# A change to a kernel

A Trainium2 kernel in raw Bass. Each change is traced through the code before it is run; then its result is given, and at the end why.

## The inputs

From the reference program:

~~~python
kernel_name = 'mk_decoder_postln_d1_seqx_r8_bbb4d6'
~~~

The reference program's inputs, by name, type and shape:

~~~text
x: float32 [16, 128, 128]
ctx_1024: float32 [16, 128, 128]
L0_attn_ln_gamma: float32 [128]
L0_attn_ln_beta: float32 [128]
L0_attn_w_qkv: float32 [128, 3072]
L0_attn_w_out: float32 [1024, 128]
L0_attn_b_out: float32 [128]
L0_ffn_gate_w: float32 [128, 8]
L0_ffn_gate_b: float32 [8]
L0_ffn_w1: float32 [8, 128, 512]
L0_ffn_b1: float32 [8, 512]
L0_ffn_w2: float32 [8, 512, 128]
L0_ffn_b2: float32 [8, 128]
L0_ffn_ln_g: float32 [128]
L0_ffn_ln_b: float32 [128]
~~~

## The kernel

This version passes the check below. Parts that the changes do not touch are left out, as marked.

~~~python
import math
from contextlib import ExitStack
import concourse.bass as bass
from concourse import mybir
F32 = mybir.dt.float32
F32R = mybir.dt.float32r
U32 = mybir.dt.uint32
I32 = mybir.dt.int32
ALU = mybir.AluOpType
ACT = mybir.ActivationFunctionType
AX = mybir.AxisListType
B, N, D = 16, 128, 128
H, HD = 16, 64
PAIRS = H // 2
QUADS = H // 4
E, F = 8, 512
# ... lines 17 to 24 left out
SLOTS = 128
GROUPS = [(0, 10), (10, B)]
# ... lines 27 to 29 left out
TOKENS = [N * (n1 - n0) for n0, n1 in GROUPS]
TILES = [(2 * T - E) // SLOTS + E for T in TOKENS]
FIRST = [0, TILES[0]]
ALL_TILES = sum(TILES)
STRIDE = [2048, 1024]
ROWS = [E * S for S in STRIDE]
TAKEN = ALL_TILES * SLOTS
# ... lines 37 to 42 left out
WIDE = 2
SETS = [(n, n + WIDE) for n in range(0, B, WIDE)]
FIRST_SETS = GROUPS[0][1] // WIDE
Z_RING = 3
PAD = 8
def head_of(t, j):
    return 4 * (t // 2) + j, t % 2
def made(count, most):
# ... lines 51 to 58 left out
def turns(iteration):
    for b in range(-3, B + 3):
        iteration(Turn(b))
def after(eng, sem, count):
    if count > 0:
        eng.wait_ge(sem, count)
def decoder_kernel(nc, x, ctx_kv, ln_gamma, ln_beta, w_qkv, w_out, b_out, gate_w, gate_b,
                   w1, b1, w2, b2, ffn_g, ffn_b, rope, masks, route, ctx_t, out):
    with ExitStack() as stack:
        def sb(name, shape, dt=F32):
            return stack.enter_context(nc.sbuf_tensor(name, shape, dt))
        def sem(name):
            return stack.enter_context(nc.semaphore(name))
        x_slots = [nc.dram_tensor(f"x_slots_{g}", (ROWS[g], W), F32, kind="Internal").ap() for g in range(2)]
        y_tokens = nc.dram_tensor("y_tokens", (TAKEN + 2 * B * N, D), F32, kind="Internal").ap()
        ps = stack.enter_context(nc.psum_tensor("ps", [128, 8, 512], F32))
        proj_ps = [ps[:, 0, :], ps[:, 1, :]]
        turn_ps = ps[:, 2, :]
        score_ps = [ps[:, 3, :], ps[:, 4, :]]
        probsT_ps = ps[:, 5, :]
        pv_ps = ps[:, 6, :]
        small_ps = ps[:, 7, 0:N]
        logits_ps = ps[:, 7, N:N + E]
        rank_ps = ps[:, 7, 256:320]
        count_ps = ps[:, 7, 384:384 + E]
        h_ps = [ps[:, 0, 0:256], ps[:, 1, 0:256]]
        oe_ps = [ps[:, 3, 0:D], ps[:, 5, 0:D]]
        xt_ps = ps[:, 4, 0:SLOTS]
        mix_ps = [ps[:, 2, 0:WIDE * D], ps[:, 6, 0:WIDE * D], ps[:, 7, 0:WIDE * D]]
        ident = sb("ident", [128, 128])
        cmask = sb("cmask", [128, 128])
        earlier = sb("earlier", [128, 128])
        ones = sb("ones", [128, 128])
        routes = sb("routes", [128, ROUTE_COLS])
        iota8 = routes[:, 0:E]
        first_row = [routes[:, E:2 * E], routes[:, 2 * E:3 * E]]
        fills = routes[0:1, 24:36]
        upto = routes[0:1, 36:100].rearrange("p (e o) -> p e o", e=E)
        tile_no = routes[0:1, 100:131]
        tile_row = routes[0:1, 131:162]
        token_row = routes[:, 162:162 + B]
        taken_row = routes[:, 162 + B:162 + B + ALL_TILES]
        ropes = sb("ropes", [128, 2, 2, HD])
        vec_rows = sb("vec_rows", [2 + E * FT, 128])
        vec_cols = sb("vec_cols", [128, 2 + E * FT])
        gamma, beta = vec_cols[:, 0:1], vec_cols[:, 1:2]
        bout_bc = sb("bout_bc", [128, D])
        gateb_bc = sb("gateb_bc", [128, E])
        ffng_bc = sb("ffng_bc", [128, D])
        ffnb_bc = sb("ffnb_bc", [128, D])
        gatew = sb("gatew", [128, E])
        b2_bc = sb("b2_bc", [128, E * D])
        half = sb("half", [128, 1])
        euler = sb("euler", [128, 1])
        hold = sb("hold", [128, 1])
        table = sb("table", [128, 1])
        zeros = sb("zeros", [128, max(FULL) * W])
# ... lines 116 to 122 left out
        ctxT_in = sb("ctxT_in", [128, 2, N])
        xc = sb("xc", [128, 2, D])
        xn_f = sb("xn_f", [128, 2, N])
        xn_hi = sb("xn_hi", [128, 2, N], F32R)
        xn_lo = sb("xn_lo", [128, 2, N], F32R)
# ... lines 128 to 130 left out
        qT = sb("qT", [128, 2, 2, PAIRS, N])
        kT = sb("kT", [128, 2, PAIRS, N])
        v_sb = sb("v_sb", [128, 2, H * HD])
        probs = sb("probs", [128, QUADS, 4, N])
# ... lines 135 to 137 left out
        probsT = sb("probsT", [128, 2, 4, N])
        diag = probs[:, 0:3, :, :].rearrange("p q (n j) t -> p (q n) j t", j=2)
        headsT = sb("headsT", [128, 2, PAIRS, N])
        y1 = sb("y1", [128, D])
        x1 = sb("x1", [128, 2, D])
        x1T = sb("x1T", [128, N])
        cdots = sb("cdots", [128, N])
        cprobs = sb("cprobs", [128, N])
        cprobsT = sb("cprobsT", [128, N])
# ... lines 147 to 149 left out
        x2T = sb("x2T", [128, 2, N])
# ... lines 151 to 168 left out
        tile_e = sb("tile_e", [1, 31])
        tile_s = sb("tile_s", [1, 31])
        tile_r = sb("tile_r", [1, 31])
        expert_of = [sb(f"expert_of_{g}", [1, TILES[g]], I32) for g in range(2)]
        row_of = [sb(f"row_of_{g}", [1, TILES[g]], I32) for g in range(2)]
        x_in = sb("x_in", [128, RING, W])
        w1_in = sb("w1_in", [128, W_RING, F])
        xT = sb("xT", [128, 3, SLOTS])
        g_sb = sb("g_sb", [128, 2, FT, SLOTS])
        y_out = sb("y_out", [128, Y_RING, D])
        y_to = sb("y_to", [128, Y_RING, 1], U32)
        y_pair = sb("y_pair", [128, B, 2, D])
        z, z1, z2 = (sb(name, [128, Z_RING, WIDE, D]) for name in ("z", "z1", "z2"))
        res = y_pair[:, :, 0, :]
        shift_3 = sb("shift_3", [128, Z_RING * WIDE])
        class Norm:
            def __init__(self, name, tiles=1):
                self.stats = sb(name + "_stats", [128, tiles, 6])
                self.mv = sb(name + "_mv", [128, tiles, 2])
                self.veps = sb(name + "_veps", [128, tiles])
                self.rstd = sb(name + "_rstd", [128, tiles])
                self.s_stats = sem(name + "_stats_made")
                self.s_mv = sem(name + "_moments_made")
                self.s_veps = sem(name + "_veps_made")
# ... lines 193 to 202 stand in the diff
                for t in range(k):
                    dve.bn_aggr(self.mv[:, at + t, :], self.stats[:, at + t, :]).then_inc(self.s_mv, 1)
                dve.wait_ge(self.s_mv, self.tiles_done)
                dve.tensor_scalar(self.veps[:, at:at + k], self.mv[:, at:at + k, 1], EPS, None,
                                  ALU.add).then_inc(self.s_veps, 1)
            def root(self, pool, n, k=1, at=0):
                pool.wait_ge(self.s_veps, n)
                pool.tensor_tensor(self.rstd[:, at:at + k], self.veps[:, at:at + k], half[:, :].to_broadcast([128, k]),
                                   ALU.pow).then_inc(self.s_rstd, 1)
            def deviation(self, act, n, k, at):
                act.wait_ge(self.s_veps, n)
                act.activation(self.veps[:, at:at + k], self.veps[:, at:at + k], ACT.Sqrt).then_inc(self.s_dev, 1)
            def invert(self, dve, n, k, at):
                dve.wait_ge(self.s_dev, n)
                dve.reciprocal(self.rstd[:, at:at + k], self.veps[:, at:at + k]).then_inc(self.s_rstd, 1)
        norm_x, norm_1, norm_2 = Norm("norm_x"), Norm("norm_1"), Norm("norm_2")
        norm_f, norm_3 = Norm("norm_f", Z_RING * WIDE), Norm("norm_3", Z_RING * WIDE)
        s_x = [sem("x_first_loaded"), sem("x_rest_loaded")]
        s_first = sem("ident_and_vectors_loaded")
        s_rope = sem("rope_tables_loaded")
        s_bout = sem("b_out_loaded")
        s_const = sem("other_consts_loaded")
        s_wqkv = [sem(f"wqkv_chunk_{c}_loaded") for c in range(6)]
        s_ctx = [sem("ctx_even_loaded"), sem("ctx_odd_loaded")]
# ... lines 227 to 268 left out
        s_rot = sem("rot_made")
        s_probs = sem("probs_normalised")
        s_biased = sem("x_biased")
        s_xn_lo = sem("xn_lo_made")
        s_logits = sem("logits_made")
        s_logits_sb = sem("logits_copied")
        s_top = sem("largest_found")
        s_where = sem("largest_experts_found")
        s_diff = sem("logit_difference_made")
        s_gexp = sem("gate_exp_made")
        s_gsteps = [sem(f"gating_{g}_steps_done") for g in range(2)]
        s_choice = sem("choice_steps_done")
        s_summed = sem("earlier_batches_summed")
        s_rank = sem("ranks_made")
        s_rsteps = sem("row_steps_done")
        s_rows = sem("rows_made")
        s_tsteps = [sem(f"tile_list_{g}_steps_done") for g in range(2)]
        s_tiles = sem("tile_list_made")
        s_scattered = [sem(f"x2_scattered_{c}") for c in range(len(ROUTED))]
        s_x_in = [sem(f"tile_x_loaded_{n}") for n in range(RING)]
        s_w1_in = [sem(f"tile_w1_loaded_{n}") for n in range(W_RING)]
        s_xt = sem("tile_x_transposed")
        s_xt_sb = sem("tile_xT_copied")
        s_h = sem("tile_hidden_made")
        s_gelu = sem("tile_gelu_made")
# ... lines 294 to 300 stand in the diff
        s_mixed_pe = sem("last_experts_mixed")
        s_shift_3 = sem("last_shift_made")
        s_res_act = sem("final_normalised_by_ScalarE")
        s_shifted = sem("residual_shifted")
        s_z = sem("ffn_scaled")
        s_y3 = sem("ffn_residual_added")
        s_res = sem("final_normalised")
        s_out = sem("out_stored")
        block = stack.enter_context(nc.Block())
        def bcast(v):
            return v.rearrange("(a n) -> a n", a=1).to_broadcast([128, v.shape[0]])
        def group_of(u):
            g = 0 if u < TILES[0] else 1
            return g, u - FIRST[g]
        @block.sync
        def _(sp):
            x_t = x.rearrange("b p d -> p b d")
            sp.dma_start(x_all[:, 0:2, 0:D], x_t[:, 0:2, :]).then_inc(s_x[0], 16)
            for c, col in enumerate(CHUNKS):
                sp.dma_start(wqkv_in[c], w_qkv[:, col:col + CHUNK]).then_inc(s_wqkv[c], 16)
                if c == 1:
                    sp.dma_start(ropes[:, :, :, :], rope).then_inc(s_rope, 16)
            sp.dma_start(bout_bc[:, :], bcast(b_out)).then_inc(s_bout, 16)
            sp.dma_start(x_all[:, 2:B, 0:D], x_t[:, 2:B, :]).then_inc(s_x[1], 16)
            others = [(wout[:, :, :], w_out.rearrange("(t p) d -> p t d", p=128)),
# ... lines 326 to 329 left out
            for dst, src in others:
                sp.dma_start(dst, src).then_inc(s_const, 16)
            def clear(g, lo, per):
                dst = x_slots[g][lo:lo + 128 * per].rearrange("(p r) d -> p (r d)", p=128)
                sp.dma_start(dst, zeros[:, 0:per * W]).then_inc(s_cleared[g], 16)
# ... lines 335 to 337 left out
            def load_ctx(n):
                after(sp, s_cross, n - 1)
                sp.dma_start(ctx_in[:, n % 2, :], ctx_kv[n]).then_inc(s_ctx[n % 2], 16)
                sp.dma_start(ctxT_in[:, n % 2, :], ctx_t[n]).then_inc(s_ctx[n % 2], 16)
            def iteration(t):
                b = t.b
                if b == -1:
                    sp.wait_ge(s_zeros, 1)
# ... lines 346 to 350 left out
                    clear_group(1, range(E))
                    clear(1, ROWS[1] - SLOTS, 1)
                if b == 2:
                    sp.wait_ge(s_wqkv_lo[0], len(VECTOR_LOWS))
                    sp.wait_ge(s_wqkv_lo[1], len(POOL_LOWS))
                    sp.dma_start(w2_sb[:, :].rearrange("p (k d) -> p k d", d=D),
                                 w2.rearrange("e (f p) d -> p (e f) d", p=128)).then_inc(s_w2, 16)
                if t.has(-1) and b < B:
                    load_ctx(b - 1)
            turns(iteration)
            def load(u):
                g, t = group_of(u)
                n = u % RING
                row = sp.value_load(row_of[g][0:1, t:t + 1]).with_bounds(min_val=0, max_val=ROWS[g] - SLOTS)
                e = sp.value_load(expert_of[g][0:1, t:t + 1]).with_bounds(min_val=0, max_val=E - 1)
                after(sp, s_xt, u - RING + 1)
                after(sp, s_y, u - RING + 1)
                sp.dma_start(x_in[:, n, :], x_slots[g][bass.ds(row, SLOTS), :]).then_inc(s_x_in[n], 16)
                after(sp, s_h, 2 * (u - W_RING) + 2)
                sp.dma_start(w1_in[:, u % W_RING, :], w1.rearrange("e d f -> (e d) f")[bass.ds(e * D, D), :]
                             ).then_inc(s_w1_in[u % W_RING], 16)
            def scattered(tiles):
                for n in range(Y_RING):
                    sp.wait_ge(s_y_out[n], 16 * len(range(n, tiles, Y_RING)))
            def pair(k):
# ... lines 376 to 381 stand in the diff
                    sp.wait_ge(s_res_act, k - FIRST_SETS + 1)
                else:
                    sp.wait_ge(s_res, min(k, FIRST_SETS) + 1)
                sp.dma_start(out[n0:n1].rearrange("b p d -> p b d"), res[:, n0:n1, :]).then_inc(s_out, 16)
            sp.wait_ge(s_tiles, 1)
            for c in range(3):
                sp.wait_ge(s_scattered[c], SCATTERED[c])
            for u in range(LEAD):
                load(u)
            load_ctx(B - 1)
            for u in range(LEAD, ALL_TILES):
                if u == FIRST[1]:
                    sp.wait_ge(s_tiles, 2)
                    for c in (3, 4):
                        sp.wait_ge(s_scattered[c], SCATTERED[c])
                load(u)
                if u == PAIRS_AFTER:
                    scattered(TILES[0])
                if PAIRS_AFTER <= u < PAIRS_AFTER + FIRST_SETS:
                    pair(u - PAIRS_AFTER)
# ... lines 402 to 409 stand in the diff
        @block.scalar
        def _(act):
            for dst, src in [(ident[:, :], masks[0]), (vec_rows[0:1, :], ln_gamma.rearrange("(a n) -> a n", a=1)),
                             (vec_rows[1:2, :], ln_beta.rearrange("(a n) -> a n", a=1)),
                             (vec_rows[2:2 + E * FT, :], b1.rearrange("e (f p) -> (e f) p", p=128))]:
                act.dma_start(dst, src).then_inc(s_first, 16)
            def wqkv_high(c):
                act.wait_ge(s_wqkv[c], 16)
                act.activation(wqkv_hi[:, c, :], wqkv_in[c], ACT.Copy).then_inc(s_wqkv_hi, 1)
            wqkv_high(0)
            wqkv_high(1)
            act.wait_ge(s_vec, 1)
            def turned_copy(u):
                act.wait_ge(s_xt, u + 1)
                act.activation(xT[:, u % 3, :], xt_ps, ACT.Copy).then_inc(s_xt_sb, 1)
            def gelu(u, which, e):
                act.wait_ge(s_h, 2 * u + which + 1)
                for j in range(2):
                    f = 2 * which + j
                    ins = act.activation(g_sb[:, u % 2, f, :], h_ps[which][:, j * SLOTS:(j + 1) * SLOTS], ACT.Gelu,
                                         bias=vec_cols[:, bass.ds(e * FT + (2 + f), 1)])
                ins.then_inc(s_gelu, 1)
            def begin():
                turned_copy(0)
# ... lines 434 to 454 left out
            def exps(b, t):
                act.wait_ge(s_negmax, 4 * b + t + 1)
                after(act, s_probsT, 4 * (b - 1) + t + 1)
                for h in range(4):
                    e = act.activation(probs[:, t, h, :], score_ps[t % 2][:, h * N:(h + 1) * N], ACT.Exp,
# ... lines 460 to 479 left out
            def iteration(t):
# ... lines 481 to 496 left out
                if t.has(-2):
                    act.activation(x1T[:, :], turn_ps[:, 0:N], ACT.Copy).then_inc(s_x1T_sb, 1)
                if t.has(2):
                    after(act, s_proj, 6 * (b + 1))
                    for xn in (xn_f, xn_hi):
                        act.activation(xn[:, t.ring(2), :], turn_ps[:, 2 * N:3 * N], ACT.Identity, bias=beta,
# ... lines 503 to 519 left out
                if t.has(-3):
                    act.wait_ge(s_x2T, b - 2)
                    act.activation(x2T[:, t.ring(-3), :], turn_ps[:, 0:N], ACT.Copy).then_inc(s_x2T_sb, 1)
# ... lines 523 to 529 left out
                if t.has(-2):
                    act.wait_ge(s_cprobsT, b - 1)
                    act.activation(cprobsT[:, :], turn_ps[:, 0:N], ACT.Copy).then_inc(s_cprobsT_sb, 1)
# ... lines 533 to 540 left out
            def gate_first(k):
                n0, n1 = SETS[k]
                act.wait_ge(s_gsteps[0 if k < FIRST_SETS else 1], 3)
                act.wait_ge(s_paired[k], 16)
                after(act, s_z, k - Z_RING + 1)
                for n in range(n0, n1):
                    ins = act.activation(z[:, k % Z_RING, n - n0, :], y_pair[:, n, 0, :], ACT.Copy,
                                         scale=pair_g[:, 2, n:n + 1])
                ins.then_inc(s_gated, 1)
            def last_norm(k):
                n0, n1 = SETS[k]
                at = k % Z_RING * WIDE
                act.wait_ge(s_shift_3, k - FIRST_SETS + 1)
                for i in range(WIDE):
                    ins = act.activation(res[:, n0 + i, :], z2[:, k % Z_RING, i, :], ACT.Identity,
                                         bias=shift_3[:, at + i:at + i + 1], scale=norm_3.rstd[:, at + i:at + i + 1])
                ins.then_inc(s_res_act, 1)
            for u in range(EARLY_TILES, ALL_TILES):
                tile(u)
                if DIAGONALS_FROM <= u < DIAGONALS_FROM + B - GROUPS[1][0]:
                    n = GROUPS[1][0] + u - DIAGONALS_FROM
                    act.wait_ge(s_gsteps[1], 3)
                    act.wait_ge(s_probsT, 4 * B)
                    act.activation(diag[:, n - GROUPS[1][0], 0, :], ident[:, :], ACT.Copy,
                                   scale=pair_g[:, 2, n:n + 1]).then_inc(s_diag[0], 1)
# ... lines 566 to 571 stand in the diff
            for k in range(FIRST_SETS, len(SETS)):
                norm_3.deviation(act, k + 1, WIDE, k % Z_RING * WIDE)
                if FIRST_SETS < k:
                    last_norm(k - 1)
        @block.gpsimd
        def _(pool):
            pool.memset(qT[HD:128, :, 0, :, :], 0.0)
            pool.memset(qT[0:HD, :, 1, :, :], 0.0).then_inc(s_blank, 1)
            pool.wait_ge(s_blank, 1)
            pool.wait_ge(s_half, 1)
            def wqkv_low(c):
                pool.wait_ge(s_wqkv_hi, c + 1)
                pool.tensor_tensor(wqkv_lo[:, c, :], wqkv_in[c], wqkv_hi[:, c, :],
                                   ALU.subtract).then_inc(s_wqkv_lo[1], 1)
            def gate_exp(g):
                pool.wait_ge(s_diff, g + 1)
                n0, n1 = GROUPS[g]
                pool.tensor_tensor(pair_g[:, 1, n0:n1], euler[:, :].to_broadcast([128, n1 - n0]), pair_g[:, 0, n0:n1],
                                   ALU.pow).then_inc(s_gexp, 1)
            def scatter(c, n, j):
                g = GROUP_OF[c]
                pool.wait_ge(s_rows, c + 1)
                pool.wait_ge(s_cleared[g], CLEARED)
                pool.indirect_dma_start(out=x_slots[g], out_offset=bass.IndirectOffsetOnAxis(ap=rows[:, j, n:n + 1], axis=0),
                                        in_=x_all[:, n, :], in_offset=None).then_inc(s_scattered[c], 16)
# ... lines 597 to 604 left out
            def normalise(b, t):
                pool.wait_ge(s_rden, 4 * b + t + 1)
                pool.tensor_tensor(probs[:, t, :, :], probs[:, t, :, :],
                                   rden[:, t, :].unsqueeze(2).to_broadcast([128, 4, N]),
# ... lines 609 to 614 left out
            def send(u):
                n = u % Y_RING
                pool.wait_ge(s_y, u + 1)
                pool.indirect_dma_start(out=y_tokens, out_offset=bass.IndirectOffsetOnAxis(ap=y_to[:, n, :], axis=0),
# ... lines 619 to 629 left out
            def iteration(t):
# ... lines 631 to 633 left out
                if t.has(-3):
                    norm_2.root(pool, b - 2)
# ... lines 636 to 652 left out
                if t.has(3):
                    norm_x.root(pool, b + 4)
# ... lines 655 to 658 left out
                if t.has(-1):
                    norm_1.root(pool, b)
# ... lines 661 to 668 left out
                    pool.wait_ge(s_xc, b + 3)
                    pool.tensor_tensor(x_all[:, b + 2, 0:D], x_all[:, b + 2, 0:D], bout_bc[:, :], ALU.add).then_inc(s_biased, 1)
                drain(b, 3)
            turns(iteration)
            for u in range(EARLY_TILES, ALL_TILES):
                send(u)
                if LATE + 2 <= u < LATE + 2 + B - ROUTED[4][0]:
                    n = ROUTED[4][0] + u - LATE - 2
                    scatter(4, n, 0)
                    scatter(4, n, 1)
                if u == LATE + 6:
                    gate_exp(1)
                if DIAGONALS_FROM <= u < DIAGONALS_FROM + B - GROUPS[1][0]:
                    n = GROUPS[1][0] + u - DIAGONALS_FROM
                    pool.wait_ge(s_gsteps[1], 3)
                    pool.wait_ge(s_probsT, 4 * B)
                    pool.tensor_scalar(diag[:, n - GROUPS[1][0], 1, :], ident[:, :], pair_g[:, 3, n:n + 1], None,
                                       ALU.mult).then_inc(s_diag[1], 1)
                if u == SHIFT_AT:
                    shift(3)
                if u == SHIFT_AT + 2:
                    shift(4)
                for k in MIX_AT:
                    if u == MIX_AT[k] + 1:
# ... lines 693 to 698 stand in the diff
            dve.memset(half[:, :], -0.5).then_inc(s_half, 1)
            dve.memset(zeros[:, :], 0.0).then_inc(s_zeros, 1)
            dve.memset(ones[:, :], 1.0)
            for buf in sums:
                dve.memset(buf[:, 0:PAD, :], 0.0)
            def rope_products(b, c):
                dve.wait_ge(s_proj, 6 * b + c + 1)
                after(dve, s_rot, 4 * b + c - 1)
                p = proj_ps[c % 2].rearrange("p (h j) -> p h j", j=HD)
                for kind, dst in ((COS, rope_cos), (SIN, rope_sin)):
                    table = ropes[:, c % 2, kind, :].unsqueeze(1).to_broadcast([128, CHUNK // HD, HD])
                    ins = dve.tensor_tensor(dst[:, c % 2, :].rearrange("p (h j) -> p h j", j=HD), p, table, ALU.mult)
                ins.then_inc(s_roped, 1)
            def row_max(b, t):
                dve.wait_ge(s_scores, 4 * b + t + 1)
                dve.tensor_reduce(negmax[:, t, :], score_ps[t % 2].rearrange("p (h k) -> p h k", h=4), AX.X,
                                  ALU.max, negate=True).then_inc(s_negmax, 1)
            def recip(b, t):
                dve.wait_ge(s_exp, 4 * b + t + 1)
                dve.reciprocal(rden[:, t, :], den[:, t, :]).then_inc(s_rden, 1)
            def heads_copy(b, r, o):
                dve.wait_ge(s_pv, 2 * b + o + 1)
                dve.tensor_copy(headsT[:, r, 4 * o:4 * o + 4, :].rearrange("p a b -> p (a b)"),
                                pv_ps).then_inc(s_heads, 1)
            def normed(norm, n, dst, src):
                dve.wait_ge(norm.s_rstd, n)
                return dve.tensor_scalar(dst, src, norm.mv[:, 0, 0:1], norm.rstd[:, 0:1], ALU.subtract, ALU.mult)
# ... lines 726 to 741 left out
            def add_marks(c):
                n0, n1 = ROUTED[c]
                k = n1 - n0
                at, count, steps = SUMS[c]
# ... lines 746 to 748 left out
                if at > PAD:
                    dve.wait_ge(s_choice, CHOICE[c - 1] + 2 + SUMS[c - 1][2])
                    dve.tensor_copy(sums[0][:, PAD, :], carried[:, :])
                dve.tensor_tensor(sums[0][:, at:at + k, :], hot[:, 0, n0:n1, :], hot[:, 1, n0:n1, :],
                                  ALU.add).then_inc(s_choice, 1)
            def sum_step(c, step):
                at, count, steps = SUMS[c]
                src, dst = sums[step % 2], sums[(step + 1) % 2]
                lo, hi, back = PAD, PAD + count, 1 << step
                dve.wait_ge(s_choice, CHOICE[c] + 2 + step)
                ins = dve.tensor_tensor(dst[:, lo:hi, :], src[:, lo:hi, :], src[:, lo - back:hi - back, :], ALU.add)
                ins.then_inc(s_choice if step < steps - 1 else s_summed, 1)
            def carry_sum(c):
                at, count, steps = SUMS[c]
# ... lines 763 to 818 left out
            def gate_difference(g):
                n0, n1 = GROUPS[g]
                dve.wait_ge(s_top, n1)
                dve.tensor_tensor(pair_g[:, 0, n0:n1], top[:, n0:n1, 1], top[:, n0:n1, 0], ALU.subtract).then_inc(s_diff, 1)
            def gate_pair(g):
                n0, n1 = GROUPS[g]
# ... lines 825 to 874 left out
            def iteration(t):
# ... lines 876 to 880 left out
                if t.has(-3):
# ... lines 882 to 886 left out
                    norm_2.moments(dve, [y2[:, :]])
# ... lines 888 to 918 left out
                if t.has(3):
                    dve.wait_ge(s_x[0 if b + 3 < 2 else 1], 16)
                    norm_x.moments(dve, [x_all[:, b + 3, 0:D]])
# ... lines 922 to 925 left out
                if t.has(-1):
# ... lines 927 to 930 left out
                    norm_1.moments(dve, [y1[:, :]])
# ... lines 932 to 944 left out
                if t.has(-3):
                    logits_copy(b - 3)
                drain(b, 3)
                if b == -3:
                    dve.wait_ge(s_vecT, 1)
                    dve.tensor_copy(vec_cols[:, :], probsT_ps[:, 0:2 + E * FT]).then_inc(s_vec, 1)
                    wqkv_low(VECTOR_LOWS[0])
                if b == -2:
                    for c in VECTOR_LOWS[1:]:
                        wqkv_low(c)
                    dve.wait_ge(s_rope, 16)
                if b == 0:
                    dve.wait_ge(s_const, CONSTS)
            turns(iteration)
            def mix(k):
                n0, n1 = SETS[k]
                dve.wait_ge(s_gated, k + 1)
                for n in range(n0, n1):
                    cell = z[:, k % Z_RING, n - n0, :]
                    ins = dve.scalar_tensor_tensor(cell, y_pair[:, n, 1, :], pair_g[:, 3, n:n + 1], cell, ALU.mult, ALU.add)
                ins.then_inc(s_mixed, 1)
            def centre(k):
                at = k % Z_RING * WIDE
                if k < FIRST_SETS:
# ... lines 969 to 977 stand in the diff
                ins.then_inc(s_z, 1)
            def add_residual(k):
                n0, n1 = SETS[k]
                at = k % Z_RING * WIDE
                dve.wait_ge(norm_f.s_rstd, k + 1)
                dve.wait_ge(s_shifted, 3 if k < FIRST_SETS else len(ROUTED))
                dve.wait_ge(s_z, k + 1)
                for i in range(WIDE):
                    ins = dve.scalar_tensor_tensor(z2[:, k % Z_RING, i, :], z1[:, k % Z_RING, i, :],
                                                   norm_f.rstd[:, at + i:at + i + 1], x_all[:, n0 + i, 0:D], ALU.mult, ALU.add)
                ins.then_inc(s_y3, 1)
                dve.wait_ge(s_y3, k + 1)
                norm_3.moments(dve, [z2[:, k % Z_RING, i, :] for i in range(WIDE)], at)
            def last_norm(k):
                n0, n1 = SETS[k]
                at = k % Z_RING * WIDE
                dve.wait_ge(norm_3.s_rstd, k + 1)
                for i in range(WIDE):
                    ins = dve.tensor_scalar(res[:, n0 + i, :], z2[:, k % Z_RING, i, :], norm_3.mv[:, at + i, 0:1],
                                            norm_3.rstd[:, at + i:at + i + 1], ALU.subtract, ALU.mult)
                ins.then_inc(s_res, 1)
            for u in range(EARLY_TILES, ALL_TILES):
                tile(u)
                if u == LATE:
# ... lines 1002 to 1009 left out
                    take_ranks(4)
                    pick_rows(4)
                    make_rows(4)
                if u == LATE + 3:
                    count_tiles(1)
                if u == LATE + 4:
                    place_tiles(1)
                if u == LATE + 5:
                    list_tiles(1)
                    gate_difference(1)
                if u == LATE + 14:
                    gate_pair(1)
                for k in MIX_AT:
                    if u == MIX_AT[k] + 3:
                        last_norm(k)
                    if u == MIX_AT[k]:
                        mix(k)
                    if u == MIX_AT[k] + 1:
                        centre(k)
                    if u == MIX_AT[k] + 2:
                        add_residual(k)
            def invert(norm, k):
                norm.invert(dve, k - FIRST_SETS + 1, WIDE, k % Z_RING * WIDE)
            def shift_of(k):
                at = k % Z_RING * WIDE
# ... lines 1035 to 1040 stand in the diff
            for k in range(FIRST_SETS, len(SETS)):
                invert(norm_f, k)
                add_residual(k)
                if FIRST_SETS < k:
                    invert(norm_3, k - 1)
                    shift_of(k - 1)
            k = len(SETS) - 1
            invert(norm_3, k)
            last_norm(k)
        @block.tensor
        def _(pe):
            pe.wait_ge(s_first, 16 * 4)
            pe.transpose(probsT_ps[:, 0:2 + E * FT], vec_rows[:, :], ident[0:2 + E * FT, 0:2 + E * FT]).then_inc(s_vecT, 1)
            def project(b, r, c):
                if c == 0:
                    pe.wait_ge(s_xn_lo, b + 1)
                if c < 2:
                    after(pe, s_v, 2 * b + c - 1)
                else:
                    pe.wait_ge(s_roped, 4 * b + c - 1)
                if b == 0:
                    engine = 0 if c in VECTOR_LOWS else 1
                    pe.wait_ge(s_wqkv_lo[engine], (VECTOR_LOWS, POOL_LOWS)[engine].index(c) + 1)
                pe.matmul(proj_ps[c % 2], xn_hi[:, r, :], wqkv_hi[:, c, :], start=True, stop=False)
                pe.matmul(proj_ps[c % 2], xn_hi[:, r, :], wqkv_lo[:, c, :], start=False, stop=False)
                pe.matmul(proj_ps[c % 2], xn_lo[:, r, :], wqkv_hi[:, c, :], start=False,
                          stop=True).then_inc(s_proj, 1)
            def turned_copied(b):
                after(pe, s_x1T_sb, made(b - 1, B))
                after(pe, s_xn, made(2 * (b + 3), 2 * B))
            def transpose_rot(b, c):
# ... lines 1072 to 1079 left out
                for p in range(4):
                    ins = pe.transpose(turn_ps[:, p * N:(p + 1) * N], rot[:, c % 2, p * 128:(p + 1) * 128], ident[:, :])
                ins.then_inc(s_rotT, 1)
            def turn_three(t):
                b = t.b
                after(pe, s_rotT_sb, made(4 * b + 4, 4 * B))
                after(pe, s_cprobsT_sb, made(b - 2, B))
                turned_copied(b - 1)
                if t.has(-2):
                    pe.wait_ge(s_x1, b - 1)
                    ins = pe.transpose(turn_ps[:, 0:N], x1[:, t.ring(-2), :], ident[:, :])
                if t.has(2):
                    pe.wait_ge(s_xc, b + 3)
                    ins = pe.transpose(turn_ps[:, 2 * N:3 * N], xc[:, t.ring(2), :], ident[:, :])
                ins.then_inc(s_turned, 1)
            def scores(b, r, t):
# ... lines 1096 to 1099 left out
                for j in range(4):
                    pair, side = head_of(t, j)
                    ins = pe.matmul(score_ps[t % 2][:, j * N:(j + 1) * N], qT[:, r, side, pair, :], kT[:, r, pair, :],
                                    start=True, stop=True)
                ins.then_inc(s_scores, 1)
            def transpose_probs(b, t):
                pe.wait_ge(s_probs, 4 * b + t + 1)
                after(pe, s_probsT_sb, 4 * b + t)
                for j in range(4):
                    ins = pe.transpose(probsT_ps[:, j * N:(j + 1) * N], probs[:, t, j, :], ident[:, :])
                ins.then_inc(s_probsT, 1)
            def values(b, r, o):
# ... lines 1112 to 1114 left out
                for j in range(8):
                    quad = 2 * o + j % 2
                    pair, side = head_of(quad, j // 2)
                    h = 2 * pair + side
                    ins = pe.matmul(pv_ps[HD * side:HD * side + HD, (j // 2) * N:(j // 2 + 1) * N],
                                    v_sb[:, r, h * HD:(h + 1) * HD], probsT[:, quad % 2, j // 2, :],
                                    start=True, stop=True)
                ins.then_inc(s_pv, 1)
            def router(n, r):
                pe.wait_ge(s_x2T_sb, n + 1)
                pe.wait_ge(s_y1, made(n + 3, B))
                pe.wait_ge(s_cdots, made(n + 2, B))
# ... lines 1127 to 1129 left out
            def ranks(c):
                n0, n1 = ROUTED[c]
                k = n1 - n0
                at, count, steps = SUMS[c]
                summed = sums[steps % 2]
                pe.wait_ge(s_summed, c + 1)
                before = summed[:, at - 1:at - 1 + k, :].rearrange("p n e -> p (n e)")
# ... lines 1137 to 1139 left out
                ins = pe.matmul(rank_ps[:, 0:k * E], ones[:, :], before, start=False, stop=True)
                if COUNTED[c]:
                    ins = pe.matmul(count_ps, ones[:, :], summed[:, PAD + count - 1, :], start=True, stop=True)
                ins.then_inc(s_rank, 1)
# ... lines 1144 to 1148 left out
            def hidden(u, which):
# ... lines 1150 to 1154 left out
                for j in range(2):
                    f = 2 * which + j
                    ins = pe.matmul(h_ps[which][:, j * SLOTS:(j + 1) * SLOTS], w1_in[:, n, f * 128:(f + 1) * 128],
                                    xT[:, u % 3, :], start=True, stop=True)
                ins.then_inc(s_h, 1)
            def expert_out(u, which, e):
# ... lines 1161 to 1165 left out
                for j in range(2):
                    f = 2 * which + j
                    ins = pe.matmul(oe_ps[u % 2], g_sb[:, u % 2, f, :], w2_sb[:, bass.ds(e * F + f * D, D)],
                                    start=(f == 0), stop=(f == FT - 1))
                if which == 1:
                    ins.then_inc(s_oe, 1)
# ... lines 1172 to 1198 left out
            def iteration(t):
# ... lines 1200 to 1207 left out
                if t.has(-3):
                    pe.wait_ge(s_cprobsT_sb, b - 2)
                    after(pe, s_y1, made(b - 1, B))
# ... lines 1211 to 1244 left out
                if t.has(-1):
# ... lines 1246 to 1251 left out
                    for p in range(PAIRS):
                        ins = pe.matmul(small_ps, headsT[:, t.ring(-1), p, :], wout[:, p, :], start=(p == 0),
                                        stop=(p == PAIRS - 1))
                    ins.then_inc(s_attn, 1)
# ... lines 1256 to 1258 left out
                if t.has(-3):
                    pe.wait_ge(s_x2, b - 2)
                    after(pe, s_rotT_sb, made(4 * (b + 1) + 1, 4 * B))
                    turned_copied(b)
                    pe.transpose(turn_ps[:, 0:N], x_all[:, b - 3, 0:D], ident[:, :]).then_inc(s_x2T, 1)
                drain(b, 2)
                if t.has(0):
                    scores(b, t.ring(0), 3)
                    transpose_probs(b, 1)
                if t.has(1):
                    transpose_rot(b + 1, 1)
                    project(b + 1, t.ring(1), 4)
                    project(b + 1, t.ring(1), 5)
                if t.has(-2):
                    pe.wait_ge(s_cexp, b - 1)
                    after(pe, s_rotT_sb, made(4 * (b + 1) + 2, 4 * B))
                    after(pe, s_x2T_sb, b - 2)
                    pe.transpose(turn_ps[:, 0:N], cprobs[:, :], ident[:, :]).then_inc(s_cprobsT, 1)
                if t.has(-3):
                    router(b - 3, t.ring(-3))
                drain(b, 3)
            turns(iteration)
            for u in range(EARLY_TILES, ALL_TILES):
                tile(u)
                if u == LATE + 1:
                    ranks(4)
            pe.wait_ge(s_rsteps, 3 * 4 + 1)
# ... lines 1286 to 1297 stand in the diff
ROUTE_COLS = 162 + B + ALL_TILES
SUMS = [(PAD, 5, 3), (PAD + 1, 4, 2), (PAD + 1, 3, 2), (PAD, 3, 2), (PAD + 1, 4, 2)]
BEGIN = (B, 0)
EARLY = {(B, 1): [0], (B, 2): [1, 2], (B, 3): [3], (B + 1, 0): [4], (B + 1, 1): [5], (B + 1, 2): [6], (B + 1, 3): [7],
         (B + 2, 0): [8], (B + 2, 1): [9], (B + 2, 2): [10], (B + 2, 3): [11]}
EARLY_TILES = 12
LATE = 12
ACT_HEADS = 8
CHOSEN = [n1 + 3 for n0, n1 in ROUTED[0:4]]
RANKED = [first + 1 for first in CHOSEN]
SCATTER_AT = {(10, 0): [(0, 0, 0)], (10, 1): [(0, 0, 1)], (10, 2): [(0, 1, 0)], (10, 3): [(0, 1, 1)],
              (11, 0): [(0, 2, 0)], (11, 1): [(0, 2, 1)], (11, 2): [(0, 3, 0)], (11, 3): [(0, 3, 1)],
              (12, 0): [(0, 4, 0)], (12, 1): [(0, 4, 1)],
              (13, 0): [(1, 5, 0)], (13, 1): [(1, 5, 1)], (13, 2): [(1, 6, 0)], (13, 3): [(1, 6, 1)],
              (14, 0): [(1, 7, 0)], (14, 1): [(1, 7, 1)],
              (14, 3): [(2, 8, 0), (2, 8, 1)], (15, 0): [(2, 9, 0), (2, 9, 1)],
              (17, 3): [(3, 10, 0), (3, 10, 1)], (18, 0): [(3, 11, 0), (3, 11, 1)], (18, 1): [(3, 12, 0), (3, 12, 1)]}
COUNTED = [False, False, True, False, True]
# ... lines 1316 to 1322 stand in the diff
        'L0_ffn_ln_b']
def shape_constants():
    import numpy as np
    inv = (1.0 / 10000.0 ** (np.arange(0, HD, 2, dtype=np.float32) / np.float32(HD))).astype(np.float32)
    angle = np.arange(N, dtype=np.float32)[:, None] * inv[None, :]
    sin, cos = np.sin(angle), np.cos(angle)
    table = np.stack([np.concatenate([cos, cos], 1), np.concatenate([sin, -sin], 1)], 1)
    rope = np.stack([table * np.float32(HD ** -0.5), table], 1).astype(np.float32)
    masks = np.zeros((3, 128, 128), np.float32)
    masks[0] = np.eye(128)
    masks[1] = np.triu(np.ones((128, 128)), 1) * -1e10
    masks[2] = np.triu(np.ones((128, 128)), 1)
    experts = np.arange(E)
    line = np.concatenate([experts, experts * STRIDE[0], experts * STRIDE[1], np.arange(12) * SLOTS,
                           (experts[None, :] <= experts[:, None]).reshape(-1), np.arange(31), np.arange(31) * SLOTS])
    line = np.broadcast_to(line, (128, line.size))
    place = np.arange(128)[:, None]
    token_row = TAKEN + 2 * (N * np.arange(B)[None, :] + place)
    taken_row = SLOTS * np.arange(ALL_TILES)[None, :] + place
    route = np.concatenate([line, token_row, taken_row], 1).astype(np.float32)
    return {"rope": rope, "masks": masks, "route": route}
def kernel(**inputs):
    import numpy as _np
    import concourse.bacc as _bacc
    from concourse import mybir as _mybir
# ... lines 1348 to 1355 left out
    args.append(nc.dram_tensor("out_0_dram", (B, N, D), F32, kind="ExternalOutput").ap())
# ... lines 1357 to 1359 left out
~~~

## The check

Each version is built for the chip and then run in the instruction-level simulator with its race detector on. The run must end, and the outputs must be finite and agree with the reference within bounds. A version can fail by a data race, a semaphore race, a deadlock, NaN or inf, wrong values, a read of memory that it has not written, or a refusal by the build. The simulator fills memory that was never written with NaN and refuses most reads of bytes that still belong to an earlier tile. The race detector takes semaphore waits and drains, with what follows from them, as order. Queue order serves between TensorE's matmuls and transposes, except in the row-tile case below; on another engine it does not order a compute instruction's write after an earlier compute instruction's read, whatever the distance. It also counts as data races, when nothing orders them, two engines on one PSUM bank and 32-partition quadrant, reads included; two matmuls from different row tiles of one tiling mode into one bank and quadrant; and two Pool instructions in which different Q7 cores both read or both write the same 16 partitions, the cores being counted from each operand's start partition. A wait on an engine's compute instruction covers its earlier compute instructions. Most reads of SBUF or PSUM bytes last written under another tensor's name are refused, padding included.

## Change 1, to the kernel above

~~~diff
--- before.py
+++ after.py
@@ -193,10 +193,12 @@
                 self.s_rstd = sem(name + "_rstd_made")
                 self.s_dev = sem(name + "_deviation_made") if tiles > 1 else None
                 self.tiles_done = 0
-            def moments(self, dve, tiles, at=0):
+            def moments(self, dve, tiles, at=0, made=None):
                 k = len(tiles)
                 self.tiles_done += k
                 for t, tile in enumerate(tiles):
+                    if made is not None:
+                        dve.wait_ge(s_mixed_pe, made + t + 1)
                     dve.bn_stats(self.stats[:, at + t, :], tile).then_inc(self.s_stats, 1)
                 dve.wait_ge(self.s_stats, self.tiles_done)
                 dve.memset(hold[:, :], 0.0)
@@ -294,7 +296,8 @@
         s_oe = sem("tile_out_made")
         s_y = sem("tile_out_biased")
         s_y_out = [sem(f"tile_out_scattered_{n}") for n in range(Y_RING)]
-        s_paired = [sem(f"pairs_loaded_{k}") for k in range(len(SETS))]
+        s_paired = [sem(f"pairs_loaded_{k}") for k in range(FIRST_SETS)]
+        s_paired_late = [sem(f"late_pairs_loaded_{n}") for n in range(GROUPS[1][0], B)]
         s_gated = sem("first_expert_gated")
         s_mixed = sem("experts_mixed")
         s_diag = [sem("gates_0_on_diagonal"), sem("gates_1_on_diagonal")]
@@ -376,6 +379,9 @@
                 n0, n1 = SETS[k]
                 src = y_tokens[TAKEN + 2 * N * n0:TAKEN + 2 * N * n1].rearrange("(n p j) d -> p n (j d)", p=N, j=2)
                 sp.dma_start(y_pair[:, n0:n1, :, :].rearrange("p n j d -> p n (j d)"), src).then_inc(s_paired[k], 16)
+            def late_pair(n):
+                src = y_tokens[TAKEN + 2 * N * n:TAKEN + 2 * N * (n + 1)].rearrange("(p j) d -> p (j d)", p=N)
+                sp.dma_start(y_pair[:, n, :, :].rearrange("p j d -> p (j d)"), src).then_inc(s_paired_late[n - GROUPS[1][0]], 16)
             def store(k):
                 n0, n1 = SETS[k]
                 if FIRST_SETS <= k < len(SETS) - 1:
@@ -402,8 +408,8 @@
             for k in range(FIRST_SETS - 1):
                 store(k)
             scattered(ALL_TILES)
-            for k in range(FIRST_SETS, len(SETS)):
-                pair(k)
+            for n in range(GROUPS[1][0], B):
+                late_pair(n)
             for k in range(FIRST_SETS - 1, len(SETS)):
                 store(k)
             sp.wait_ge(s_out, 16 * len(SETS))
@@ -566,6 +572,7 @@
                 for k in MIX_AT:
                     if u == MIX_AT[k]:
                         gate_first(k)
+            gate_first(FIRST_SETS - 1)
             act.activation(table[:, :], euler[:, :], ACT.Sqrt)
             for k in range(FIRST_SETS, len(SETS)):
                 norm_f.deviation(act, k + 1, WIDE, k % Z_RING * WIDE)
@@ -693,6 +700,9 @@
                         norm_f.root(pool, k + 1, WIDE, k % Z_RING * WIDE)
                     if u == MIX_AT[k] + 2:
                         norm_3.root(pool, k + 1, WIDE, k % Z_RING * WIDE)
+            k = FIRST_SETS - 1
+            norm_f.root(pool, k + 1, WIDE, k % Z_RING * WIDE)
+            norm_3.root(pool, k + 1, WIDE, k % Z_RING * WIDE)
         @block.vector
         def _(dve):
             dve.memset(euler[:, :], math.exp(INV_TEMP))
@@ -969,9 +979,8 @@
                     dve.wait_ge(s_mixed, k + 1)
                     mixed = [z[:, k % Z_RING, i, :] for i in range(WIDE)]
                 else:
-                    dve.wait_ge(s_mixed_pe, k - FIRST_SETS + 1)
                     mixed = [mix_ps[k - FIRST_SETS][:, i * D:(i + 1) * D] for i in range(WIDE)]
-                norm_f.moments(dve, mixed, at)
+                norm_f.moments(dve, mixed, at, None if k < FIRST_SETS else SETS[k][0] - GROUPS[1][0])
                 for i in range(WIDE):
                     ins = dve.scalar_tensor_tensor(z1[:, k % Z_RING, i, :], mixed[i], norm_f.mv[:, at + i, 0:1],
                                                    ffng_bc[:, :], ALU.subtract, ALU.mult)
@@ -1035,6 +1044,9 @@
                 dve.wait_ge(norm_3.s_rstd, k + 1)
                 dve.scalar_tensor_tensor(shift_3[:, at:at + WIDE], norm_3.mv[:, at:at + WIDE, 0], -1.0,
                                          norm_3.rstd[:, at:at + WIDE], ALU.mult, ALU.mult).then_inc(s_shift_3, 1)
+            mix(FIRST_SETS - 1)
+            centre(FIRST_SETS - 1)
+            add_residual(FIRST_SETS - 1)
             last_norm(FIRST_SETS - 1)
             for k in range(FIRST_SETS, len(SETS)):
                 centre(k)
@@ -1286,12 +1298,12 @@
             pe.wait_ge(s_diag[0], B - GROUPS[1][0])
             pe.wait_ge(s_diag[1], B - GROUPS[1][0])
             for k in range(FIRST_SETS, len(SETS)):
-                pe.wait_ge(s_paired[k], 16)
                 for i, n in enumerate(range(*SETS[k])):
+                    pe.wait_ge(s_paired_late[n - GROUPS[1][0]], 16)
                     place = mix_ps[k - FIRST_SETS][:, i * D:(i + 1) * D]
                     pe.matmul(place, diag[:, n - GROUPS[1][0], 0, :], y_pair[:, n, 0, :], start=True, stop=False)
                     ins = pe.matmul(place, diag[:, n - GROUPS[1][0], 1, :], y_pair[:, n, 1, :], start=False, stop=True)
-                ins.then_inc(s_mixed_pe, 1)
+                    ins.then_inc(s_mixed_pe, 1)
 VECTOR_LOWS, POOL_LOWS = [0, 2, 3], [1, 4, 5]
 CONSTS = 16 * 9
 CLEARED = 16 * (E + 1)
@@ -1316,7 +1328,7 @@
 SHIFT_AT = 22
 CHOICE = [sum(1 + SUMS[q][2] + (not COUNTED[q]) for q in range(c)) for c in range(len(ROUTED))]
 PAIRS_AFTER = 33
-MIX_AT = {0: 31, 1: 34, 2: 37, 3: 40, 4: 43}
+MIX_AT = {0: 31, 1: 34, 2: 37, 3: 40}
 DIAGONALS_FROM = 27
 _INS = ['x', 'ctx_1024', 'L0_attn_ln_gamma', 'L0_attn_ln_beta', 'L0_attn_w_qkv', 'L0_attn_w_out', 'L0_attn_b_out',
         'L0_ffn_gate_w', 'L0_ffn_gate_b', 'L0_ffn_w1', 'L0_ffn_b1', 'L0_ffn_w2', 'L0_ffn_b2', 'L0_ffn_ln_g',
~~~

### Trace

1. The hunks, in order.
- `moments` gains `made`; when it is set, DVE waits on `s_mixed_pe` for `made + t + 1` before each `bn_stats`.
- `s_paired` shrinks to `FIRST_SETS` semaphores; `s_paired_late` adds one per batch 10..15.
- SP: `late_pair(n)` loads `y_pair[:, n]`.
- SP: the tail calls `late_pair` for six batches in place of `pair(5..7)`.
- ACT: `gate_first(4)` comes after the tile loop.
- Pool: two `root` calls for k = 4 come after the loop.
- DVE `centre`: the set-wide `s_mixed_pe` wait goes; `made` is passed for late sets.
- DVE: `mix(4)`, `centre(4)`, `add_residual(4)` come after the loop.
- PE: per-batch wait on `s_paired_late` and per-batch increment of `s_mixed_pe`.
- `MIX_AT` loses entry 4.

2. Constants. `GROUPS = [(0, 10), (10, 16)]`, `WIDE = 2`, so `SETS` has 8 entries and `FIRST_SETS = 5`. `TOKENS = [1280, 768]`. `TILES[0] = 2552//128 + 8 = 27` and `TILES[1] = 1528//128 + 8 = 19`, so `ALL_TILES = 46` and the last u is 45. The old entry 4:43 put `last_norm(4)` at u = 46, outside the loop, which explains the existing `last_norm(FIRST_SETS - 1)` after it. Now all of set 4 runs there. Entry 3:40 ends at u = 43, inside.

3. Can the moved set 4 deadlock? SP runs `pair(4)` at u = 37, so `s_paired[4]` reaches 16. ACT `gate_first(4)` also needs `s_z >= 2`, given by `centre(1)` at u = 35. DVE `mix(4)` needs `s_gated >= 5`, then `centre(4)` makes `norm_f.s_veps` 5. Pool's `norm_f.root` at 5 raises `s_rstd` to 5, which `add_residual(4)` takes; its moments raise `norm_3.s_veps` to 5, Pool's second root follows, and `last_norm(4)` takes it. SP's stores 0..3 need only `s_res >= 4`, met at u = 43. The chain runs forward with no cycle.

4. Are the ring slots free for set 4? Slot 4 % 3 = 1, last used by set 1. ACT writes `z[:, 1]` only after `s_z >= 2`, so `centre(1)` has finished with it. DVE writes `z2[:, 1]` in `add_residual(4)`, and its earlier reader is `last_norm(1)` at u = 37. The wait on `norm_f.s_rstd >= 5` goes through Pool to the veps increment of set 4, issued after that reader, and a wait on an engine's compute instruction covers its earlier compute instructions. Those accesses are ordered.

5. Late loads. `y_tokens[TAKEN + 256*n : TAKEN + 256*(n+1)]` is 256 rows, viewed as 128 by (2·128). The destination `y_pair[:, n, :, :]` is 128 by 256, matching. The first is n = 10, index 0; the last is n = 15, index 5; six semaphores exist. `scattered(ALL_TILES)` precedes them all, so the DRAM rows have landed. Each semaphore carries one DMA of 16 and is waited at 16, so no two loads mix. The semaphore total grows by 3; other declarations are left out, so the total cannot be formed.

6. Counts of `s_mixed_pe`. PE increments once per batch: 1..6. For k = 5, `made = 10 - 10 = 0` and the waits are 1 and 2; k = 6 gives 3 and 4; k = 7 gives 5 and 6. Each value belongs to the batch whose tile is about to be read. The later `scalar_tensor_tensor` over `mixed[i]` comes after both waits. The data dependence therefore closes, for columns 0:128 and 128:256 alike.

7. Do PE and DVE ever hold the same bank at once? `mix_ps` is banks 2, 6 and 7, one bank per set with both batches in it: `mix_ps[0] = ps[:, 2, 0:WIDE * D]`. For k = 5, i = 0, PE writes `ps[:, 2, 0:128]` and its `ins.then_inc(s_mixed_pe, 1)` now sits inside the batch loop, giving 1. PE's next wait is `pe.wait_ge(s_paired_late[n - GROUPS[1][0]], 16)` with n = 11, set by an SP DMA. PE then writes `ps[:, 2, 128:256]` with all 128 output partitions.

8. Meanwhile DVE in `centre(5)` passes `dve.wait_ge(s_mixed_pe, 1)` and issues `bn_stats` over `ps[:, 2, 0:128]`, all four quadrants. Is this read ordered before PE's batch 11 matmuls? PE waits on no DVE semaphore there; the SP load of batch 11 is issued directly after that of batch 10, with no intervening wait on DVE. Is it ordered after them? The only DVE wait before it is for value 1; value 2 is waited on just before the second `bn_stats`. Neither direction has an edge.

9. Do disjoint columns help? The Trainium skill's page "PSUM — Partial Sum Buffer" says a TensorE write beside a VectorE read in one bank and 32-partition quadrant collides even at disjoint columns, and asks for a guard by bank and quadrant. The check counts the pair as a data race. The `start=True` of batch 11 clears bits but not the data of batch 10, whose group is closed, so values are not the issue.

10. Do the other sets repeat it? For k = 6, wait 3 lets DVE read bank 6 while batch 13 is to be written into bank 6. For k = 7, wait 5 does the same with bank 7 and batch 15. In simulated time DVE may be busy enough that PE is already past those, but there is still no ordering edge. The old code incremented only after both batches and waited once before the first read, which supplied exactly the missing edge.

11. Remaining places. ACT `last_norm(5)` writes `res[:, 10]`, which PE read in `y_pair[:, 10, 0, :]`. It follows `s_shift_3`, and DVE reached that only after `s_mixed_pe >= 2`, which covers PE's reads. For `store(4)`, the wait is `s_res >= 5`; for `store(7)` it is `s_res >= 6`; both are reached. For `norm_f.deviation(act, 6, ...)`, `s_veps` 6 comes from `centre(5)`, after set 4's 5. These close.

12. Weighing. Set 4's move, the load shapes and the counts hold. What remains is the first `bn_stats` of each late set against PE's second batch in the same bank, unordered on every schedule because no semaphore joins them. It leads to no hang and probably no wrong value, so the forecast is a reported data race on a PSUM bank, first on bank 2.

Verdict before the run: it fails with a data race (chance of passing: 4 in 100).

### Result

The version failed with a data race.

~~~text
PsumBankConflict: PSUM bank conflict (core 0): DVE READ(ps) and the earlier PE WRITE(ps) both use PSUM bank 2, partitions 0-31, and nothing orders them: the earlier instruction is PE instruction #1988 and engine DVE is only synchronized with PE instructions through #1986.
Prior Instruction I-11952 :  PE Matmult out=[dt.float32@ps_set+1152:[[4096, 128], [1, 128]]] in=[dt.float32@y_pair_set+2944:[[4096, 128], [1, 128]], dt.float32@probs_set+384:[[2048, 128], [1, 128]]] start_tensor_calc=False stop_tensor_calc=True tile_size=(128, 128) tile_position=(0, 0)  update:S[last_experts_mixed]++1
Current Instruction I-7210 : DVE BNStats wait:S[last_experts_mixed]>=1 out=[dt.float32@norm_f_stats_set+24:[[36, 128], [1, 6]]] in=[dt.float32@ps_set+1024:[[4096, 128], [1, 128]]]  update:S[norm_f_stats_made]++1
~~~

## Trying a fix

Step 8 found this: PE #1988 writes `ps_set+1152`, batch 11's columns of bank 2, while `BNStats` from `+1024` waits only for 1, synchronized through #1986. Step 10 names both repeats. One bank per batch keeps the finer waits; banks 0, 1, 4 are idle after the tiles.

~~~diff
--- before.py
+++ after.py
@@ -85,5 +85,5 @@
         oe_ps = [ps[:, 3, 0:D], ps[:, 5, 0:D]]
         xt_ps = ps[:, 4, 0:SLOTS]
-        mix_ps = [ps[:, 2, 0:WIDE * D], ps[:, 6, 0:WIDE * D], ps[:, 7, 0:WIDE * D]]
+        mix_ps = [ps[:, bank, 0:D] for bank in (2, 0, 6, 1, 7, 4)]
         ident = sb("ident", [128, 128])
         cmask = sb("cmask", [128, 128])
@@ -980,5 +980,5 @@
                     mixed = [z[:, k % Z_RING, i, :] for i in range(WIDE)]
                 else:
-                    mixed = [mix_ps[k - FIRST_SETS][:, i * D:(i + 1) * D] for i in range(WIDE)]
+                    mixed = [mix_ps[n - GROUPS[1][0]] for n in range(*SETS[k])]
                 norm_f.moments(dve, mixed, at, None if k < FIRST_SETS else SETS[k][0] - GROUPS[1][0])
                 for i in range(WIDE):
@@ -1301,5 +1301,5 @@
                 for i, n in enumerate(range(*SETS[k])):
                     pe.wait_ge(s_paired_late[n - GROUPS[1][0]], 16)
-                    place = mix_ps[k - FIRST_SETS][:, i * D:(i + 1) * D]
+                    place = mix_ps[n - GROUPS[1][0]]
                     pe.matmul(place, diag[:, n - GROUPS[1][0], 0, :], y_pair[:, n, 0, :], start=True, stop=False)
                     ins = pe.matmul(place, diag[:, n - GROUPS[1][0], 1, :], y_pair[:, n, 1, :], start=False, stop=True)
~~~

Each batch's writes and DVE reads now have a bank of their own, and the per-batch count orders them. The new risk is ScalarE's last reads of `h_ps` and `xt_ps` in banks 0, 1 and 4. PE's late loads follow `scattered(ALL_TILES)`, hence every tile's output and the copies it needed; the tile helpers' own waits are likely enough too. An unprinted use of `mix_ps` or a hidden second fault remains possible, but weighs little. Chance of passing: 88 in 100.

The patched version passed the check.

The pass bears out the bank conflict as the cause and shows the moved set 4 clean under the simulator and its race detector; the patched version was not run on a chip. The patch cures the fault and gives up none of the change: the loads, increments and waits stay per batch. Its price is three more banks in the tail. The three hunks only work together, and `i` in PE's `enumerate` loop is now unused. That banks 0, 1 and 4 are free by then rests in part on tile code that is left out; the pass supports it in the simulator.

## Why change 1 failed

The deciding rule, in the check and on the Trainium skill's page "PSUM — Partial Sum Buffer", is that two engines in one bank and quadrant need an order even at disjoint columns. Before the change, PE incremented `s_mixed_pe` once after both batches of a set, and DVE waited for that before its first read of the bank. A chip would be exposed too: where the accesses overlap, the page reports `PSUM_COLLISION` and mostly wrong reads.

The trace in hindsight. Steps 7 and 8 decided it: one bank per set, an increment per batch, and no semaphore from DVE to PE; both hold. Step 12's hedge "probably no wrong value" was not tested, and step 9's "values are not the issue" holds only for what `start=True` clears; on a chip the PSUM page reports mostly wrong data for colliding reads. The open semaphore total of step 5, which rested on left-out lines, is settled for the build, since the failing version ran and the patched version adds none. The pass also supports steps 3, 4 and 11 in the simulator. Step 10's further pairs, in banks 6 and 7, were not reported separately; the patched version separates them as well.

To carry over. When a semaphore is split from once per group to once per item so that a reader can start earlier, check whether a later item of the producer lies in the same PSUM bank and 32-partition quadrant as that read and, if so, whether something orders the two. Disjoint columns do not separate two engines there, reads included.
